# A change to a kernel

A Trainium2 kernel in raw Bass. Each change is traced through the code before it is run; then its result is given, and at the end why.

## The inputs

From the reference program:

~~~python
kernel_name = 'mk_conv_seq_d1_conv_nhwc768_r4_406329'
_drawn_inputs = setup_inputs
def setup_inputs(seed: int=0):
    np.random.seed(seed)
    _w = jnp.asarray
    def _rec_inputs():
        import jax
        import jax.numpy as jnp
        _gk = jax.random.key(seed)
        x = -0.0002221 + 1 * jax.random.normal(jax.random.fold_in(_gk, 1), (8, 16, 16, 192), jnp.float32)
        return x
    x = _rec_inputs()
    def _L0_conv_setup():
        import jax, jax.numpy as jnp
        import numpy as np
        B, H, W, C = (8, 16, 16, 192)
        HEADS = 12
        KD = C // HEADS
        WS = 14
        MLP_DIM = 768
        EPS = 1e-06
        def layer_norm(x, g, b):
            mu = jnp.mean(x, axis=-1, keepdims=True)
            var = jnp.var(x, axis=-1, keepdims=True)
            return (x - mu) * jax.lax.rsqrt(var + EPS) * g + b
        key = jax.random.key(seed)
        ks = jax.random.split(key, 10)
        s = 0.02
        return {'x': jax.random.normal(ks[0], (B, H, W, C), jnp.float32), 'ln1_g': jnp.ones((C,), jnp.float32), 'ln1_b': jnp.zeros((C,), jnp.float32), 'qkv_w': jax.random.normal(ks[1], (C, 3 * C), jnp.float32) * s, 'qkv_b': jnp.zeros((3 * C,), jnp.float32), 'proj_w': jax.random.normal(ks[2], (C, C), jnp.float32) * s, 'proj_b': jnp.zeros((C,), jnp.float32), 'rel_h': jax.random.normal(ks[3], (2 * WS - 1, KD), jnp.float32) * s, 'rel_w': jax.random.normal(ks[4], (2 * WS - 1, KD), jnp.float32) * s, 'ln2_g': jnp.ones((C,), jnp.float32), 'ln2_b': jnp.zeros((C,), jnp.float32), 'mlp_w1': jax.random.normal(ks[5], (C, MLP_DIM), jnp.float32) * s, 'mlp_b1': jnp.zeros((MLP_DIM,), jnp.float32), 'mlp_w2': jax.random.normal(ks[6], (MLP_DIM, C), jnp.float32) * s, 'mlp_b2': jnp.zeros((C,), jnp.float32)}
    _L0_conv_all = _L0_conv_setup()
    _L0_conv_in = {k: v for k, v in _L0_conv_all.items() if k in ('ln1_g', 'ln1_b', 'qkv_w', 'qkv_b', 'proj_w', 'proj_b', 'rel_h', 'rel_w', 'ln2_g', 'ln2_b', 'mlp_w1', 'mlp_b1', 'mlp_w2', 'mlp_b2')}
    del _L0_conv_all
    return {'x': x, 'L0_conv_ln1_g': _L0_conv_in['ln1_g'], 'L0_conv_ln1_b': _L0_conv_in['ln1_b'], 'L0_conv_qkv_w': _L0_conv_in['qkv_w'], 'L0_conv_qkv_b': _L0_conv_in['qkv_b'], 'L0_conv_proj_w': _L0_conv_in['proj_w'], 'L0_conv_proj_b': _L0_conv_in['proj_b'], 'L0_conv_rel_h': _L0_conv_in['rel_h'], 'L0_conv_rel_w': _L0_conv_in['rel_w'], 'L0_conv_ln2_g': _L0_conv_in['ln2_g'], 'L0_conv_ln2_b': _L0_conv_in['ln2_b'], 'L0_conv_mlp_w1': _L0_conv_in['mlp_w1'], 'L0_conv_mlp_b1': _L0_conv_in['mlp_b1'], 'L0_conv_mlp_w2': _L0_conv_in['mlp_w2'], 'L0_conv_mlp_b2': _L0_conv_in['mlp_b2']}
def setup_inputs(seed=0):
    import zlib
    import numpy as np
    out = dict(_drawn_inputs(seed))
    spreads = {'L0_conv_ln1_g': (1.0, 0.6),
     'L0_conv_ln1_b': (0.0, 0.8),
     'L0_conv_qkv_b': (0.0, 0.283),
     'L0_conv_proj_b': (0.0, 0.1),
     'L0_conv_ln2_g': (1.0, 0.6),
     'L0_conv_ln2_b': (0.0, 0.8),
     'L0_conv_mlp_b1': (0.0, 0.279),
     'L0_conv_mlp_b2': (0.0, 0.1)}
    factors = {'L0_conv_qkv_w': 6.735, 'L0_conv_rel_h': 8.0, 'L0_conv_rel_w': 8.0}
    for name, (base, spread) in spreads.items():
        noise = np.random.default_rng([zlib.crc32(name.encode()), seed]).standard_normal(out[name].shape)
        drawn = base * np.exp(spread * noise) if base else spread * noise
        out[name] = jnp.asarray(drawn.astype(out[name].dtype))
    for name, factor in factors.items():
        out[name] = (out[name] * factor).astype(out[name].dtype)
    return out
~~~

## The kernel

This version passes the check below. Parts that the changes do not touch are left out, as marked.

~~~python
from contextlib import ExitStack
import concourse.bass as bass
from concourse import mybir
F32 = mybir.dt.float32
F32R = mybir.dt.float32r
ACT = mybir.ActivationFunctionType
ALU = mybir.AluOpType
AX = mybir.AxisListType
B, H, W, C = 8, 16, 16, 192
HEADS = 12
KD = C // HEADS
WS = 14
MLP = 768
EPS = 1e-6
NIMG = H * W
T = B * NIMG
P = 128
NT = T // P
CHUNK = 512
NCH = T // CHUNK
WIN = WS * WS
HALF = WIN // 2
SIDE = WS * (W - WS)
REST = NIMG - WIN
MAIN = B * WIN
PAIR = 2 * REST
# ... lines 27 to 30 left out
R_MASK = R_BIAS + 4 * WS
R_MAX = R_MASK + 6
ROWS = R_MAX + 2
# ... lines 34 to 46 stand in the diff
    x_tiles = x.rearrange("b h w c -> (b h w) c").rearrange("(t p) c -> p t c", p=P)
    out_tiles = out.rearrange("b h w c -> (b h w) c").rearrange("(t p) c -> p t c", p=P)
    with ExitStack() as ctx:
        base = -(-nc.sbuf_base // 32) * 32
        def room(at, *tensors):
            placed = []
            for name, shape, *dt in tensors:
                placed.append(nc.alloc_sbuf_tensor_at(name, shape, dt[0] if dt else F32, offset=at))
                n = 4
                for k in shape[1:]:
                    n *= k
                at += -(-n // 32) * 32
            assert at <= nc.sbuf_usable_end, (at, nc.sbuf_usable_end)
            return at, placed
# ... lines 61 to 71 stand in the diff
        split, (hl0, hl1, hl2, bias8, bias4) = room(
            end, ("hl0", [P, 2, T]), ("hl1", [P, 2, KCOLS]), ("hl2", [P, 2, KCOLS]), ("bias8", [P, 2, 2, T]),
            ("bias4", [P, 2, T]))
# ... lines 75 to 85 stand in the diff
        _, (reld8, reld4) = room(split, ("reld8", [P, 2, 2 * WS - 1, A8]), ("reld4", [P, 2, 2 * WS - 1, HEADS - A8]))
        htw = (bias8[:, 0, 0], bias8[:, 1, 0])
# ... lines 88 to 95 stand in the diff
            "w_in", "rel_in", "rel_zero", "x0_in", "x1_in", "x2_in", "x3_in", "kst_in", "qst_in", "ops_const", "bs_ready", "v_ones",
            "var_ready", "std_ready", "rstd_ready", "xn_ready", "tp_done", "ht0_ready", "ht1_ready",
            "proj_done", "xf_ready", "hi_ready", "lo_ready", "bias_done", "bhi_ready", "blo_ready",
# ... lines 99 to 105 stand in the diff
        o_in = [s["o_in"], s["o_in1"]]
        const_in = [s["c0_in"], s["c1_in"], s["c2_in"]]
        x_in = [s["x0_in"], s["x1_in"], s["x2_in"], s["x3_in"]]
        G1A, B1A, G1B, B1B, G2A, B2A, G2B, B2B = range(8)
        BQKV = 8
        BM1 = 11
        SCL = 17
# ... lines 113 to 116 left out
        def bias_views(v):
            kind, b = v // 4, v % 4
            r0, r1 = (0, 112) if kind < 2 else (0, 56) if kind == 2 else (64, 120)
            bank = ps[r0:r1, 4 + v % 4, :].rearrange("p (j i t) -> p j i t", j=4, i=B)
# ... lines 121 to 132 left out
            if kind % 2 == 0:
                src = (bank[:, 0:n, :, 0:WS], bank[:, 0:n, :, WS:W], bank[:, 2:4])
# ... lines 135 to 141 stand in the diff
            def load_x(c):
                sp.dma_start(xt[:, c % 2], x_tiles[:, 4 * c:4 * c + 4, :]).then_inc(x_in[c], 16)
            load_x(0)
            sp.dma_start(ident[:], ident_in).then_inc(s["w_in"], 16)
            sp.dma_start(vec[:], vectors).then_inc(s["w_in"], 16)
# ... lines 147 to 165 left out
            def load_operands(h):
# ... lines 167 to 177 left out
                src = hl[tk][rk:rk + KD]
                sp.dma_start(k[0:2 * KD], src[:, 0:1].to_broadcast([KD, 2, KCOLS])).then_inc(sl, 16)
                sp.dma_start(k[2 * KD:R_BIAS], src[:, 1]).then_inc(sl, 16)
                if h == 0:
                    sp.wait_ge(s["bhi_ready"], 8)
                    sp.wait_ge(s["blo_ready"], 8)
                if h == A8:
                    sp.wait_ge(s["bhi_ready"], 16)
                    sp.wait_ge(s["blo_ready"], 16)
                for a_ in range(2):
                    if h < A8:
                        src = bias8[h:h + A8 * (WS - 1) + 1:A8, a_]
                    else:
# ... lines 191 to 207 stand in the diff
                sp.wait_ge(s["tp_done"], 2 * (c - 1))
# ... lines 209 to 211 left out
            load_operands(1)
# ... lines 213 to 237 stand in the diff
            sp.wait_ge(s["y_out"], 16 * (NT // 2))
        @block.gpsimd
        def _(pool):
            g = nc.gpsimd
            n_chain = [0]
            def after(ins):
                n_chain[0] += 1
                ins.then_inc(s["chain_pool"], 1)
                pool.wait_ge(s["chain_pool"], n_chain[0])
            def normalise(c):
                pool.wait_ge(x_in[c], 16)
                pool.wait_ge(s["rstd_ready"], c + 1)
                for k in range(4):
                    t = 4 * c + k
                    g.tensor_scalar(xt[:, c % 2, k], xt[:, c % 2, k], rstd[:, t:t + 1], nmr[:, t:t + 1],
                                    ALU.mult, ALU.add).then_inc(s["xn_ready"], 1)
# ... lines 254 to 276 left out
            def pads(m, n):
                b_ = bs[:, m:m + 1].to_broadcast([P, WIN])
                g.tensor_copy(hi[m][:, PADS:KCOLS].bitcast(F32R), b_).then_inc(s["pads_ready"], 1)
                pool.wait_ge(s["pads_ready"], 2 * n + 1)
                g.tensor_tensor(lo[m][:, PADS:KCOLS].bitcast(F32R), b_, hi[m][:, PADS:KCOLS],
                                ALU.subtract).then_inc(s["pads_ready"], 1)
# ... lines 283 to 295 stand in the diff
                    c = t // 4
                    pool.wait_ge(s["xn2_ready"], t + 1)
                    g.tensor_tensor(xres[:, 4 * c:4 * c + 4], xres[:, 4 * c:4 * c + 4],
                                    rb[:, 1:2].to_broadcast([P, 4, C]), ALU.add).then_inc(s["xb2_ready"], 1)
        @block.scalar
        def _(act):
# ... lines 302 to 305 left out
            def channels0(c):
                act.wait_ge(s["tp_done"], 2 * c + 1)
                a.activation(ht0[:, c * CHUNK:(c + 1) * CHUNK], ps[:, c % 2, :], ACT.Identity,
                             scale=vec[:, G1A:G1A + 1], bias=vec[:, B1A:B1A + 1]).then_inc(s["ht0_ready"], 1)
# ... lines 310 to 330 left out
            def shifts(h):
# ... lines 332 to 338 stand in the diff
                if h == 0 and gi == 0:
                    act.wait_ge(s["blo_ready"], 16)
                b0 = 2 + 2 * (n % 2)
                if gi < 4:
                    k = 4 * h + gi
                    if k >= 2:
                        act.wait_ge(s["pv_done"], 6 * ((k - 2) // 4) + (k - 2) % 4 + 1)
                    a.activation(pm[:, gi % 2], ps[0:HALF, b0:b0 + 2, 0:2 * WIN], ACT.Exp).then_inc(s["exp_done"], 1)
                elif gi == 4:
                    if h:
                        act.wait_ge(s["pv_done"], 6 * h)
# ... lines 350 to 381 stand in the diff
            n_chain = [0]
            def after(ins):
                n_chain[0] += 1
                ins.then_inc(s["chain_dve"], 1)
                dve.wait_ge(s["chain_dve"], n_chain[0])
# ... lines 387 to 393 left out
            def rstd_of(t0, t1):
                after(v_.reciprocal(rstd[:, t0:t1], std[:, t0:t1]))
                return v_.scalar_tensor_tensor(nmr[:, t0:t1], mv[:, t0:t1, 0], -1.0, rstd[:, t0:t1], ALU.mult, ALU.mult)
# ... lines 397 to 432 left out
                            v_.tensor_copy(o, i).then_inc(s["htw_ready"], 1)
# ... lines 434 to 455 left out
            for u in range(10):
                dve.wait_ge(s["v_done"], u + 1)
                n = HALF if u < 8 else PAIR
                src = ps[0:n, u % 4, 0:2 * C].rearrange("p (k h d) -> p k h d", k=2, h=HEADS)
                dst = v_main[:, 2 * u:2 * u + 2] if u < 8 else v_rest[:, 2 * (u - 8):2 * (u - 8) + 2]
# ... lines 461 to 464 left out
            for v in range(16):
                dve.wait_ge(s["bhi_ready"], v + 1)
                for src, high, low in bias_views(v):
# ... lines 468 to 484 stand in the diff
                n, p_ = nmax[:, h % 2], parts[:, h % 2]
                views = ((n[:, 0:2 * B], p_[:, 0:2 * B], p_[:, 2 * B:4 * B]),
# ... lines 487 to 492 left out
                o.then_inc(s["parts_ready"], 1)
            for h in range(HEADS):
# ... lines 495 to 564 stand in the diff
                pe.wait_ge(s["ht0_ready"], c + 1)
                pe.wait_ge(s["ht1_ready"], c + 1)
                for m in range(3):
# ... lines 568 to 570 left out
                    for k, (wt, ht) in enumerate(((wq0, ht0), (wq1, ht1))):
                        o = mm(ps[:, 4 + u % 4, :], wt[:, P * m:P * (m + 1)], ht[:, cols], start=(k == 0), stop=(k == 1))
                    o.then_inc(s["proj_done"], 1)
# ... lines 574 to 580 stand in the diff
            for u in range(10):
                if u < 4:
                    pe.wait_ge(s["ht0_ready"], NCH)
                    pe.wait_ge(s["ht1_ready"], NCH)
                if u == 0:
                    pe.wait_ge(s["htw_ready"], 2 * NCH + 4)
                if u >= 4:
                    pe.wait_ge(s["v_ready"], u - 3)
                for k in range(2):
                    n, c0 = (HALF, HALF * (2 * u + k)) if u < 8 else (PAIR, MAIN + PAIR * (2 * (u - 8) + k))
# ... lines 591 to 596 left out
            for v in range(16):
# ... lines 598 to 603 left out
                src = natural(xf0 if kind < 2 else xf2, 0, B)
                for j in range(4):
                    idx = 4 * b + j
                    shift0 = WS - 1 - idx % WS
                    r = src[:, :, idx, :] if kind in (0, 2) else src[:, :, :, idx]
                    o = mm(ps[part, 4 + v % 4, P * j:P * (j + 1)], table[:, shift0 * nh:(shift0 + WS) * nh], r,
# ... lines 610 to 625 stand in the diff
                        o = mm(ps[0:HALF, bank, WIN * t:WIN * (t + 1)],
                               q[0:R_MASK, WIN * n + HALF * t:WIN * n + HALF * (t + 1)],
                               kk[0:R_MASK, WIN * n:WIN * (n + 1)], start=True, stop=True)
                else:
                    c0 = MAIN + PAIR * (n - B)
                    mm(ps[0:PAIR, bank, 0:PAIR], q[0:R_MAX, c0:c0 + PAIR], kk[0:R_MAX, c0:c0 + PAIR], start=True, stop=True)
                    o = mm(ps[0:PAIR, bank, PAIR:PAIR + WIN], q[0:R_MAX, c0:c0 + PAIR], kk[0:R_MAX, PADS:KCOLS],
                           start=True, stop=True)
# ... lines 634 to 640 stand in the diff
                q, kk, b0 = qop[h % RING], kop[h % RING], 2 + 2 * (n % 2)
                if gi == 0:
                    pe.wait_ge(shift_in[h % 2], 32 * (h // 2 + 1))
                if n >= 2:
                    pe.wait_ge(s["exp_done"], n - 1)
                if h == 0 and gi < 2:
# ... lines 647 to 653 stand in the diff
                                   q[:, WIN * img:WIN * (img + 1)], start=True, stop=True)
# ... lines 655 to 658 left out
                else:
                    for p_ in range(NP):
                        c0 = MAIN + PAIR * p_
# ... lines 662 to 664 left out
            def sums(h, gi):
                pe.wait_ge(s["exp_done"], 6 * h + gi + 1)
                if gi == 0 and h:
                    pe.wait_ge(s["osb_ready"], 2 * h - 1)
                if gi == 4 and h:
                    pe.wait_ge(s["osb_ready"], 2 * h)
# ... lines 671 to 678 stand in the diff
                    for t in range(2):
                        for p_ in range(NP):
                            o = mm(ps[32 * p_:32 * p_ + VD, 7, 0:PAIR], v_pad[:, h, :],
                                   ppad[:, t, PAIR * p_:PAIR * (p_ + 1)], start=(t == 0), stop=False)
                else:
                    for p_ in range(NP):
# ... lines 685 to 744 stand in the diff
                    if u >= 2:
                        pe.wait_ge(s["y_ready"], u - 1)
# ... lines 747 to 758 stand in the diff
            second_layer(NCH - 1)
# ... lines 760 to 783 left out
    for n, (_, _, cls) in enumerate(cols[WIN:WIN + PAIR]):
        q[R_MASK + cls, 2 * WIN + n] = 1.0
    return k[R_BIAS:], q[R_MASK:]
def kernel(**inputs):
# ... lines 788 to 808 left out
    rows = np.zeros((3, C), np.float32)
# ... lines 810 to 823 stand in the diff
    args = {n: nc.dram_tensor(f"in_{n}", a.shape, _mybir.dt.from_np(a.dtype), kind="ExternalInput").ap()
# ... lines 825 to 829 left out
~~~

## The check

Each version is built for the chip and then run in the instruction-level simulator with its race detector on. The run must end, and the outputs must be finite and agree with the reference within bounds. A version can fail by a data race, a semaphore race, a deadlock, NaN or inf, wrong values, a read of memory that it has not written, or a refusal by the build. The simulator fills memory that was never written with NaN and refuses most reads of bytes that still belong to an earlier tile.

## Change 1, to the kernel above

~~~diff
--- before.py
+++ after.py
@@ -34,13 +34,15 @@
 MASKED = -1.0e30
 A8 = 8
 VD = KD + 1
-H0 = P // VD
-D0, D1 = VD * H0, VD * (HEADS - H0)
 QUAD = 2 * WIN + PAIR
 RING = 3
+LEAD = 7
 NMAX = 2 * (2 * B + NP)
 def natural(ap, img0, n):
     return ap[:, img0 * NIMG:(img0 + n) * NIMG].rearrange("p (i h w) -> p i h w", i=n, h=H)
+def images_of(group):
+    first = 4 * (group % 2) + group // 2
+    return first, first + 2
 def rest(ap):
     return ap[:, MAIN:T].rearrange("p (i t) -> p i t", i=B)
 def window_attention_block(nc, x, qkv_w, proj_w, mlp_w1, mlp_w2, vectors, rows, rel, kconst, qconst, selector, ident_in, out):
@@ -61,11 +63,11 @@
         def sem(name):
             return ctx.enter_context(nc.semaphore(name))
         ps = ctx.enter_context(nc.psum_tensor("ps", [P, 8, 512], F32))
-        end, (ident, vec, vbias, bs, stats, mv, var, std, rstd, nmr, nmax, parts, shift,
+        end, (ident, vec, vbias, bs, stats, mv, var, std, rstd, nmr, nmax, parts, shift, den,
               v_main, v_rest, v_pad, kst, qop0, qop1, kop0, kop1) = room(
             base, ("ident", [P, P]), ("vec", [P, 32]), ("vbias", [P, C]), ("bs", [P, 3]), ("stats", [P, NT, 6]),
             ("mv", [P, NT, 2]), ("var", [P, NT]), ("std", [P, NT]), ("rstd", [P, NT]), ("nmr", [P, NT]),
-            ("nmax", [PAIR, 2, NMAX // 2]), ("parts", [PAIR, 2, NMAX]), ("shift", [NMAX, 2, PAIR]),
+            ("nmax", [PAIR, 2, NMAX // 2]), ("parts", [PAIR, 2, NMAX]), ("shift", [NMAX, 2, PAIR]), ("den", [P, QUAD // 2]),
             ("v_main", [HALF, 2 * B, HEADS, VD]), ("v_rest", [PAIR, NP, HEADS, VD]),
             ("v_pad", [HALF, HEADS, VD]), ("kst", [ROWS, 512]), ("qop0", [ROWS, T], F32R), ("qop1", [ROWS, T], F32R),
             ("kop0", [ROWS, KCOLS], F32R), ("kop1", [ROWS, KCOLS], F32R))
@@ -75,11 +77,14 @@
         hl = (hl0, hl1, hl2)
         hi, lo = [a[:, 0] for a in hl], [a[:, 1] for a in hl]
         bias = (bias8[:, 0], bias8[:, 1], bias4)
-        late, (xres, xn2, h20, h21, gl, w10, w11, w2t, wp0, wp1, on0, rb, sel, rec) = room(
-            end, ("xres", [P, NT, C]), ("xn2", [P, NT, C]), ("h20", [P, T]), ("h21", [C - P, T]),
-            ("gl", [P, 2, 6, CHUNK]), ("w10", [P, MLP]), ("w11", [C - P, MLP]), ("w2t", [P, 6, C]), ("wp0", [D0, C]),
-            ("wp1", [D1, C]), ("on0", [P, T]), ("rb", [P, 2, C]), ("sel", [P, 2, P]), ("rec", [P, 2, 2, CHUNK]))
+        late, (xres, xn2, h2h, h2l, h2s, full0, full1, gl, w10, w10h, w10l, w11, w11s, w11l, w2t, wp0, wp1, on0, rb, sel) = room(
+            end, ("xres", [P, NT, C]), ("xn2", [P, NT, C]), ("h2h", [P, 2, CHUNK], F32R), ("h2l", [P, 2, CHUNK], F32R),
+            ("h2s", [P, 2, CHUNK], F32R), ("full0", [P, CHUNK]), ("full1", [C - P, CHUNK]),
+            ("gl", [P, 2, 6, CHUNK]), ("w10", [P, MLP]), ("w10h", [P, MLP], F32R), ("w10l", [P, MLP], F32R),
+            ("w11", [P, MLP]), ("w11s", [P, MLP], F32R), ("w11l", [C - P, MLP], F32R), ("w2t", [P, 6, C]),
+            ("wp0", [P, C]), ("wp1", [C - P, C]), ("on0", [P, T]), ("rb", [P, 2, C]), ("sel", [A8, P]))
         assert late <= split
+        gl_at = end + 2 * 4 * NT * C + 3 * 8 * CHUNK + 2 * 4 * CHUNK
         _, (xt, ht0, ht1, xf0, xf2, xf1, wq0, wq1, relc) = room(
             split, ("xt", [P, 2, 4, C]), ("ht0", [P, T]), ("ht1", [C - P, T]), ("xf0", [P, T]), ("xf2", [P, T]),
             ("xf1", [P, T]), ("wq0", [P, 3 * C]), ("wq1", [C - P, 3 * C]), ("relc", [P, 2, 2 * WS - 1]))
@@ -88,8 +93,9 @@
         _, (qop2, kop2, pm, ppad, prest, osb, ot0, ot1) = room(
             split, ("qop2", [ROWS, T], F32R), ("kop2", [ROWS, KCOLS], F32R), ("pm", [HALF, 2, 2, 2 * WIN]),
             ("ppad", [HALF, 2, B * REST]), ("prest", [PAIR, B * REST]), ("osb", [P, 2, QUAD]),
-            ("ot0", [P, T]), ("ot1", [P, T]))
-        _, (on1,) = room(split, ("on1", [P, T]))
+            ("ot0", [P, T]), ("ot1", [C - P, T]))
+        _, (on1,) = room(split, ("on1", [C - P, T]))
+        rd = nc.alloc_sbuf_tensor_at("rd", [A8, 2, T], F32, offset=gl_at)
         qop, kop = (qop0, qop1, qop2), (kop0, kop1, kop2)
         xf = (xf0, xf1, xf2)
         s = {n: sem(n) for n in (
@@ -99,7 +105,7 @@
             "v_done", "v_ready", "op_in", "op_in1", "op_in2", "s_done", "max_ready", "mt_done", "shift_ready", "shift_in", "shift_in1",
             "st_done", "exp_done", "pv_done", "osb_ready", "o_in", "o_in1", "psum_zero",
             "late_in", "rden_ready", "bc_done", "on_ready", "pr_done", "x2_ready", "st2_var", "st2_std", "st2_rstd", "xn2_ready",
-            "tp2_done", "h20_ready", "h21_ready", "m1_done", "gl_ready", "m2_done", "y_ready", "y_out", "chain_dve", "chain_pool", "xpb_ready", "parts_ready", "xb2_ready", "pads_ready", "c0_in", "c1_in", "c2_in", "reld_ready", "htw_ready",
+            "tp2_done", "h2h_ready", "h2l_ready", "w1_split", "m1_done", "gl_ready", "m2_done", "y_ready", "y_out", "chain_dve", "chain_pool", "xpb_ready", "parts_ready", "rd0_in", "rd1_in", "xb2_ready", "pads_ready", "c0_in", "c1_in", "c2_in", "reld_ready", "htw_ready",
         )}
         op_in = [s["op_in"], s["op_in1"], s["op_in2"]]
         shift_in = [s["shift_in"], s["shift_in1"]]
@@ -135,7 +141,14 @@
             else:
                 src = (bank[:, 0:n, :, 0:WS], bank[:, :, :, WS:H], bank[:, 2:4, :, 0:WS])
             return list(zip(src, places(0), places(1)))[:3 if b == 3 else 2]
+        def score_bank(h, n):
+            return (13 * h + n - (1 if 0 < h and n < 2 else 0)) % 2
+        def max_bank(h):
+            return (13 * h + (14 if h + 1 < HEADS else 12)) % 2
+        def spread_bank(k, j):
+            return (max_bank(HEADS - 1) + 1 + j) % 2
         N_OP = 6 * 16
+        N_LATE = 13 * 16
         block = ctx.enter_context(nc.Block())
         @block.sync
         def _(sp):
@@ -191,17 +204,13 @@
                         n, r0 = HEADS - A8, 64 * a_ + h - A8
                         src = bias4[r0:r0 + n * (WS - 1) + 1:n]
                     sp.dma_start(q[R_BIAS + 2 * WS * a_:R_BIAS + 2 * WS * (a_ + 1)], src).then_inc(sl, 16)
-            def load_shift(h):
-                q = qop[h % RING].bitcast(F32)[R_MAX:ROWS]
-                sp.wait_ge(s["shift_ready"], h + 1)
-                sp.dma_start(q[:, 0:MAIN], shift[0:4 * B, h % 2, 0:HALF]).then_inc(shift_in[h % 2], 16)
-                sp.dma_start(q[:, MAIN:T], shift[4 * B:NMAX, h % 2]).then_inc(shift_in[h % 2], 16)
             def store_heads_output(h):
                 sp.wait_ge(s["osb_ready"], 2 * (h + 1))
-                dst, r0 = (ot0, VD * h) if h < H0 else (ot1, VD * (h - H0))
+                sp.dma_start(den[8 * h:8 * (h + 1)], osb[KD:P:32, h % 2]).then_inc(o_in[h % 2], 16)
+                dst, r0 = (ot0, KD * h) if h < A8 else (ot1, KD * (h - A8))
                 for j in range(4):
-                    sp.dma_start(dst[r0:r0 + VD, QUAD * j:QUAD * (j + 1)],
-                                 osb[32 * j:32 * j + VD, h % 2]).then_inc(o_in[h % 2], 16)
+                    sp.dma_start(dst[r0:r0 + KD, QUAD * j:QUAD * (j + 1)],
+                                 osb[32 * j:32 * j + KD, h % 2]).then_inc(o_in[h % 2], 16)
             sp.wait_ge(s["kst_in"], 32)
             lay_constants(0)
             for c in range(2, NCH):
@@ -213,25 +222,28 @@
             sp.wait_ge(s["bhi_ready"], 16)
             sp.wait_ge(s["blo_ready"], 16)
             lay_constants(2)
-            load_shift(0)
             for h in range(HEADS):
                 if h + 2 < HEADS:
                     load_operands(h + 2)
-                if h + 1 < HEADS:
-                    load_shift(h + 1)
-                store_heads_output(h)
-                if h == HEADS - 2:
+                if h:
+                    store_heads_output(h - 1)
+                if h == HEADS - 3:
                     for r in range(RING):
                         sp.wait_ge(op_in[r], N_OP * (HEADS // RING))
+                    for dst, src in ((w10[:], mlp_w1[0:P]), (w11[0:C - P], mlp_w1[P:C]), (w11[C - P:P], mlp_w1[P:C]),
+                                     (sel[:], selector), (rb[:, 0], rows[1:2, :].to_broadcast([P, C])),
+                                     (rb[:, 1], rows[2:3, :].to_broadcast([P, C])),
+                                     (w2t[:], mlp_w2.rearrange("(m p) c -> p m c", p=P)),
+                                     (wp0[:], proj_w[0:P]), (wp1[:], proj_w[P:C])):
+                        sp.dma_start(dst, src).then_inc(s["late_in"], 16)
                     for t in range(0, NT, 4):
                         sp.dma_start(xres[:, t:t + 4], x_tiles[:, t:t + 4]).then_inc(s["late_in"], 16)
-                    for dst, src in ((w10[:], mlp_w1[0:P]), (w11[:], mlp_w1[P:C]),
-                                     (w2t[:], mlp_w2.rearrange("(m p) c -> p m c", p=P)),
-                                     (wp0[:], proj_w[0:D0]), (wp1[:], proj_w[D0:D0 + D1]),
-                                     (rb[:, 0], rows[1:2, :].to_broadcast([P, C])),
-                                     (rb[:, 1], rows[2:3, :].to_broadcast([P, C])),
-                                     (sel[:], selector)):
-                        sp.dma_start(dst, src).then_inc(s["late_in"], 16)
+                if h == HEADS - 1:
+                    sp.wait_ge(s["rden_ready"], 1)
+                    sp.dma_start(rd[:, 0], den[0:8 * A8]).then_inc(s["rd0_in"], 16)
+            store_heads_output(HEADS - 1)
+            sp.wait_ge(s["rden_ready"], 2)
+            sp.dma_start(rd[0:HEADS - A8, 1], den[8 * A8:8 * HEADS]).then_inc(s["rd1_in"], 16)
             for t in range(0, NT, 2):
                 sp.wait_ge(s["y_ready"], t // 2 + 1)
                 sp.dma_start(out_tiles[:, t:t + 2], xn2[:, t:t + 2]).then_inc(s["y_out"], 16)
@@ -283,13 +295,13 @@
             pads(1, 0)
             pads(2, 1)
             pool.wait_ge(s["pads_ready"], 4)
-            pool.wait_ge(s["late_in"], 12 * 16)
+            pool.wait_ge(s["late_in"], N_LATE)
             for c in range(NCH):
                 g.tensor_tensor(xres[:, 4 * c:4 * c + 4], xres[:, 4 * c:4 * c + 4],
                                 rb[:, 0:1].to_broadcast([P, 4, C]), ALU.add).then_inc(s["xpb_ready"], 1)
             for t in range(NT):
-                if t == 0:
-                    pool.wait_ge(s["st2_rstd"], 1)
+                if t % (NT // 2) == 0:
+                    pool.wait_ge(s["st2_rstd"], t // (NT // 2) + 1)
                 g.tensor_scalar(xn2[:, t], xres[:, t], rstd[:, t:t + 1], nmr[:, t:t + 1],
                                 ALU.mult, ALU.add).then_inc(s["xn2_ready"], 1)
                 if t % 4 == 3:
@@ -332,7 +344,11 @@
                 act.wait_ge(s["mt_done"], h + 1)
                 if h >= 2:
                     act.wait_ge(shift_in[h % 2], 32 * (h // 2))
-                a.copy(shift[:, h % 2].bitcast(F32R), ps[0:NMAX, 0, 0:PAIR]).then_inc(s["shift_ready"], 1)
+                a.copy(shift[:, h % 2].bitcast(F32R), ps[0:NMAX, max_bank(h), 0:PAIR]).then_inc(s["shift_ready"], 1)
+                act.wait_ge(s["shift_ready"], h + 1)
+                q = qop[h % RING].bitcast(F32)[R_MAX:ROWS]
+                act.dma_start(q[:, 0:MAIN], shift[0:4 * B, h % 2, 0:HALF]).then_inc(shift_in[h % 2], 16)
+                act.dma_start(q[:, MAIN:T], shift[4 * B:NMAX, h % 2]).then_inc(shift_in[h % 2], 16)
             def exp_group(h, gi):
                 n = 6 * h + gi
                 act.wait_ge(s["st_done"], n + 1)
@@ -350,32 +366,48 @@
                     a.activation(ppad[:], ps[0:HALF, b0:b0 + 2, 0:B * REST], ACT.Exp).then_inc(s["exp_done"], 1)
                 else:
                     a.activation(prest[:], ps[0:PAIR, b0, 0:B * REST], ACT.Exp).then_inc(s["exp_done"], 1)
-            def outputs(h):
+            def main_output(h):
                 if h >= 2:
-                    act.wait_ge(o_in[h % 2], 4 * 16 * (h // 2))
+                    act.wait_ge(o_in[h % 2], 5 * 16 * (h // 2))
+                act.wait_ge(s["pv_done"], 6 * h + 4)
+                a.copy(osb[:, h % 2, 0:2 * WIN], ps[:, 6, 0:2 * WIN]).then_inc(s["osb_ready"], 1)
+            def rest_output(h):
                 act.wait_ge(s["pv_done"], 6 * h + 6)
-                a.copy(osb[:, h % 2, 0:2 * WIN], ps[:, 6, 0:2 * WIN]).then_inc(s["osb_ready"], 1)
                 a.copy(osb[:, h % 2, 2 * WIN:QUAD], ps[:, 7, 0:PAIR]).then_inc(s["osb_ready"], 1)
             shifts(0)
             for h in range(HEADS):
                 for gi in range(6):
-                    if gi == 5 and h + 1 < HEADS:
+                    exp_group(h, gi)
+                    if gi == 0 and h:
+                        rest_output(h - 1)
+                    if gi == (13 - LEAD) // 2 and h + 1 < HEADS:
                         shifts(h + 1)
-                    exp_group(h, gi)
-                outputs(h)
-            act.wait_ge(s["st2_var"], 1)
-            a.activation(std[:], var[:], ACT.Sqrt).then_inc(s["st2_std"], 1)
+                main_output(h)
+            rest_output(HEADS - 1)
+            for k in range(2):
+                n = slice(NT // 2 * k, NT // 2 * (k + 1))
+                act.wait_ge(s["st2_var"], k + 1)
+                a.activation(std[:, n], var[:, n], ACT.Sqrt).then_inc(s["st2_std"], 1)
+            def second_channels(c):
+                if c >= 2:
+                    act.wait_ge(s["m1_done"], 6 * (c - 1))
+                act.wait_ge(s["tp2_done"], 2 * c + 1)
+                a.activation(h2h[:, c % 2], ps[:, 6 + c % 2, :], ACT.Identity,
+                             scale=vec[:, G2A:G2A + 1], bias=vec[:, B2A:B2A + 1]).then_inc(s["h2h_ready"], 1)
+                act.wait_ge(s["tp2_done"], 2 * c + 2)
+                a.activation(h2s[0:C - P, c % 2], ps[0:C - P, c % 2, :], ACT.Identity,
+                             scale=vec[0:C - P, G2B:G2B + 1], bias=vec[0:C - P, B2B:B2B + 1]).then_inc(s["h2h_ready"], 1)
+            second_channels(0)
             for c in range(NCH):
-                act.wait_ge(s["tp2_done"], 2 * c + 1)
-                a.activation(h20[:, c * CHUNK:(c + 1) * CHUNK], ps[:, c % 2, :], ACT.Identity,
-                             scale=vec[:, G2A:G2A + 1], bias=vec[:, B2A:B2A + 1]).then_inc(s["h20_ready"], 1)
                 for m in range(6):
                     n = 6 * c + m
                     act.wait_ge(s["m1_done"], n + 1)
                     if c >= 2 and m == 0:
                         act.wait_ge(s["m2_done"], 2 * (c - 1))
-                    a.activation(gl[:, c % 2, m], ps[:, 4 + n % 2, :], ACT.Gelu,
+                    a.activation(gl[:, c % 2, m], ps[:, 2 + n % 2, :], ACT.Gelu,
                                  bias=vec[:, BM1 + m:BM1 + m + 1]).then_inc(s["gl_ready"], 1)
+                    if m == 3 and c + 1 < NCH:
+                        second_channels(c + 1)
         @block.vector
         def _(dve):
             v_ = nc.vector
@@ -468,17 +500,17 @@
                     o = v_.tensor_tensor(low.bitcast(F32R), src, high, ALU.subtract)
                 o.then_inc(s["blo_ready"], 1)
             def maxima(h, n):
-                k = 12 * h + n
+                k, bank = 12 * h + n, score_bank(h, n)
                 dve.wait_ge(s["s_done"], k + 1)
                 if n == 0 and h >= 2:
                     dve.wait_ge(s["mt_done"], h - 1)
                 if n < B:
                     v_.tensor_reduce(nmax[0:HALF, h % 2, 2 * n:2 * n + 2],
-                                     ps[0:HALF, k % 2, 0:2 * WIN].rearrange("p (t k) -> p t k", t=2),
+                                     ps[0:HALF, bank, 0:2 * WIN].rearrange("p (t k) -> p t k", t=2),
                                      AX.X, ALU.max, negate=True).then_inc(s["max_ready"], 1)
                 else:
                     p_ = 2 * B + n - B
-                    v_.tensor_reduce(nmax[:, h % 2, p_:p_ + 1], ps[0:PAIR, k % 2, 0:PAIR + WIN],
+                    v_.tensor_reduce(nmax[:, h % 2, p_:p_ + 1], ps[0:PAIR, bank, 0:PAIR + WIN],
                                      AX.X, ALU.max, negate=True).then_inc(s["max_ready"], 1)
             def maxima_parts(h):
                 dve.wait_ge(s["max_ready"], 12 * (h + 1))
@@ -495,70 +527,99 @@
                 for n in range(12):
                     maxima(h, n)
                 maxima_parts(h)
+            dve.wait_ge(o_in[0], 5 * 16 * A8 // 2)
+            dve.wait_ge(o_in[1], 5 * 16 * A8 // 2)
+            v_.reciprocal(den[0:8 * A8], den[0:8 * A8]).then_inc(s["rden_ready"], 1)
+            dve.wait_ge(s["late_in"], N_LATE)
+            v_.tensor_copy(w10h[:], w10[:])
+            after(v_.tensor_copy(w11s[:], w11[:]))
+            v_.tensor_tensor(w10l[:], w10[:], w10h[:], ALU.subtract).then_inc(s["w1_split"], 1)
+            v_.tensor_tensor(w11l[:], w11[0:C - P], w11s[0:C - P], ALU.subtract).then_inc(s["w1_split"], 1)
             def tokens_of(ap, j):
-                n = natural(ap, 0, B)
-                return (n[:, j:j + 5:4, 0:WS, 0:WS], n[:, 2 * j:2 * j + 2, 0:WS, WS:W], n[:, 2 * j:2 * j + 2, WS:H, :])
+                n = natural(ap, 2 * j, 2)
+                return n[:, :, 0:WS, 0:WS], n[:, :, 0:WS, WS:W], n[:, :, WS:H, :]
             def in_quadrant(ap):
                 r = ap[:, 2 * WIN:QUAD].rearrange("p (i t) -> p i t", i=2)
                 return (ap[:, 0:2 * WIN].rearrange("p (i h w) -> p i h w", i=2, h=WS),
                         r[:, :, 0:SIDE].rearrange("p i (h w) -> p i h w", h=WS),
                         r[:, :, SIDE:REST].rearrange("p i (h w) -> p i h w", w=W))
-            for k in range(2):
-                dve.wait_ge(o_in[k], 4 * 16 * HEADS // 2)
+            def normalise(k, j):
+                dst, src, n = ((on0, ot0, P), (on1, ot1, C - P))[k]
+                dve.wait_ge(s["bc_done"], 4 * k + j + 1)
+                for d, x1, x2 in zip(tokens_of(dst[0:n], j), in_quadrant(src[0:n, QUAD * j:QUAD * (j + 1)]),
+                                     in_quadrant(ps[0:n, spread_bank(k, j), :])):
+                    o = v_.tensor_tensor(d, x1, x2, ALU.mult)
+                o.then_inc(s["on_ready"], 1)
             for j in range(4):
-                dve.wait_ge(s["bc_done"], j + 1)
-                for kc, n in ((0, D0), (1, D1)):
-                    o = v_.reciprocal(rec[0:n, j % 2, kc], ps[0:n, 2 * (j % 2) + kc, :])
+                normalise(0, j)
+            dve.wait_ge(o_in[0], 5 * 16 * HEADS // 2)
+            dve.wait_ge(o_in[1], 5 * 16 * HEADS // 2)
+            v_.reciprocal(den[8 * A8:8 * HEADS], den[8 * A8:8 * HEADS]).then_inc(s["rden_ready"], 1)
+            def residual(c):
+                for u in (2 * c, 2 * c + 1):
+                    dve.wait_ge(s["pr_done"], u + 1)
+                    dve.wait_ge(s["xpb_ready"], c + 1)
+                    v_.tensor_tensor(xres[:, 2 * u:2 * u + 2], ps[:, 2 + u % 4, 0:2 * C].rearrange("p (k c) -> p k c", k=2),
+                                     xres[:, 2 * u:2 * u + 2], ALU.add).then_inc(s["x2_ready"], 1)
+                for u in (2 * c, 2 * c + 1):
+                    dve.wait_ge(s["x2_ready"], u + 1)
+                    for t in (2 * u, 2 * u + 1):
+                        o = v_.bn_stats(stats[:, t], xres[:, t])
                 after(o)
-                for kc, (n, o_, src) in enumerate(((D0, on0, ot0), (D1, on1, ot1))):
-                    for d, x1, x2 in zip(tokens_of(o_[0:n], j), in_quadrant(src[0:n, QUAD * j:QUAD * (j + 1)]),
-                                         in_quadrant(rec[0:n, j % 2, kc])):
-                        o = v_.tensor_tensor(d, x1, x2, ALU.mult)
-                    o.then_inc(s["on_ready"], 1)
-            for u in range(NT // 2):
-                dve.wait_ge(s["pr_done"], u + 1)
-                dve.wait_ge(s["xpb_ready"], u // 2 + 1)
-                v_.tensor_tensor(xres[:, 2 * u:2 * u + 2], ps[:, 4 + u % 4, 0:2 * C].rearrange("p (k c) -> p k c", k=2),
-                                 xres[:, 2 * u:2 * u + 2], ALU.add).then_inc(s["x2_ready"], 1)
-                dve.wait_ge(s["x2_ready"], u + 1)
-                for t in (2 * u, 2 * u + 1):
-                    o = v_.bn_stats(stats[:, t], xres[:, t])
-            after(o)
-            for t in range(NT):
-                o = v_.bn_aggr(mv[:, t], stats[:, t])
-            after(o)
-            v_.tensor_scalar(var[:], mv[:, :, 1], EPS, None, ALU.add).then_inc(s["st2_var"], 1)
-            dve.wait_ge(s["st2_std"], 1)
-            rstd_of(0, NT).then_inc(s["st2_rstd"], 1)
-            def second_channels1(c):
+                for t in range(4 * c, 4 * c + 4):
+                    o = v_.bn_aggr(mv[:, t], stats[:, t])
+                if c % 2:
+                    after(o)
+                    n = slice(4 * c - 4, 4 * c + 4)
+                    v_.tensor_scalar(var[:, n], mv[:, n, 1], EPS, None, ALU.add).then_inc(s["st2_var"], 1)
+            def second_rstd(k):
+                dve.wait_ge(s["st2_std"], k + 1)
+                rstd_of(NT // 2 * k, NT // 2 * (k + 1)).then_inc(s["st2_rstd"], 1)
+            normalise(1, 0)
+            normalise(1, 1)
+            residual(0)
+            normalise(1, 2)
+            residual(1)
+            normalise(1, 3)
+            second_rstd(0)
+            residual(2)
+            residual(3)
+            second_rstd(1)
+            def second_channels_lo(c):
                 dve.wait_ge(s["tp2_done"], 2 * c + 2)
-                v_.tensor_scalar(h21[:, c * CHUNK:(c + 1) * CHUNK], ps[0:64, 2 + c % 2, :], vec[0:64, G2B:G2B + 1],
-                                 vec[0:64, B2B:B2B + 1], ALU.mult, ALU.add).then_inc(s["h21_ready"], 1)
+                v_.tensor_scalar(full0[:], ps[:, 6 + c % 2, :], vec[:, G2A:G2A + 1], vec[:, B2A:B2A + 1], ALU.mult, ALU.add)
+                after(v_.tensor_scalar(full1[:], ps[0:C - P, c % 2, :], vec[0:C - P, G2B:G2B + 1],
+                                       vec[0:C - P, B2B:B2B + 1], ALU.mult, ALU.add))
+                dve.wait_ge(s["h2h_ready"], 2 * c + 2)
+                if c >= 2:
+                    dve.wait_ge(s["m1_done"], 6 * (c - 1))
+                v_.tensor_tensor(h2l[:, c % 2], full0[:], h2h[:, c % 2], ALU.subtract).then_inc(s["h2l_ready"], 1)
+                v_.tensor_tensor(h2s[C - P:P, c % 2], full1[:], h2s[0:C - P, c % 2], ALU.subtract).then_inc(s["h2l_ready"], 1)
             def results(c):
                 for u in (2 * c, 2 * c + 1):
                     dve.wait_ge(s["m2_done"], u + 1)
                     dve.wait_ge(s["xb2_ready"], c + 1)
-                    v_.tensor_tensor(xn2[:, 2 * u:2 * u + 2], ps[:, 6 + u % 2, 0:2 * C].rearrange("p (k c) -> p k c", k=2),
+                    v_.tensor_tensor(xn2[:, 2 * u:2 * u + 2], ps[:, 4 + u % 2, 0:2 * C].rearrange("p (k c) -> p k c", k=2),
                                      xres[:, 2 * u:2 * u + 2], ALU.add).then_inc(s["y_ready"], 1)
-            second_channels1(0)
+            second_channels_lo(0)
             for c in range(NCH):
                 if c + 1 < NCH:
-                    second_channels1(c + 1)
+                    second_channels_lo(c + 1)
                 results(c)
         @block.tensor
         def _(pe):
             mm = nc.tensor.matmul
             pe.wait_ge(s["w_in"], 11 * 16)
-            def transposes(c, src, ready, done, evac0, evac1):
+            def transposes(c, src, ready, done, banks, evac, n):
                 pe.wait_ge(ready, 4 * (c + 1))
                 if c >= 2:
-                    pe.wait_ge(evac0, c - 1)
-                    pe.wait_ge(evac1, c - 1)
+                    for e in evac:
+                        pe.wait_ge(e, n * (c - 1))
                 for k in range(4):
-                    o = nc.tensor.transpose(ps[:, c % 2, P * k:P * (k + 1)], src(c, k)[:, 0:P], ident[:])
+                    o = nc.tensor.transpose(ps[:, banks[0] + c % 2, P * k:P * (k + 1)], src(c, k)[:, 0:P], ident[:])
                 o.then_inc(done, 1)
                 for k in range(4):
-                    o = nc.tensor.transpose(ps[0:64, 2 + c % 2, P * k:P * (k + 1)], src(c, k)[:, P:C], ident[:])
+                    o = nc.tensor.transpose(ps[0:64, banks[1] + c % 2, P * k:P * (k + 1)], src(c, k)[:, P:C], ident[:])
                 o.then_inc(done, 1)
             def project(c):
                 cols = slice(c * CHUNK, (c + 1) * CHUNK)
@@ -574,7 +635,7 @@
             def early_src(c, k):
                 return xt[:, c % 2, k]
             for c in range(NCH):
-                transposes(c, early_src, s["xn_ready"], s["tp_done"], s["ht0_ready"], s["ht1_ready"])
+                transposes(c, early_src, s["xn_ready"], s["tp_done"], (0, 2), (s["ht0_ready"], s["ht1_ready"]), 1)
                 if c:
                     project(c - 1)
             project(NCH - 1)
@@ -610,16 +671,18 @@
                            start=True, stop=True)
                 o.then_inc(s["bias_done"], 1)
             def score_piece(h, n):
-                k = 12 * h + n
-                q, kk, bank = qop[h % RING], kop[h % RING], k % 2
+                k, bank = 12 * h + n, score_bank(h, n)
+                q, kk = qop[h % RING], kop[h % RING]
                 if n == 0:
                     pe.wait_ge(op_in[h % RING], N_OP * (h // RING + 1))
                     pe.wait_ge(const_in[h % RING], 5 * 16)
                     if h == 0:
                         pe.wait_ge(s["v_ready"], 10)
-                    else:
-                        pe.wait_ge(s["shift_ready"], h)
-                if k >= 2:
+                if h and n == 2:
+                    pe.wait_ge(s["max_ready"], k)
+                elif h and n == 3:
+                    pe.wait_ge(s["shift_ready"], h)
+                elif k >= 2:
                     pe.wait_ge(s["max_ready"], k - 1)
                 if n < B:
                     for t in range(2):
@@ -634,7 +697,9 @@
                 o.then_inc(s["s_done"], 1)
             def max_rows(h):
                 pe.wait_ge(s["parts_ready"], h + 1)
-                nc.tensor.transpose(ps[0:NMAX, 0, 0:PAIR], parts[:, h % 2, :],
+                if h + 1 < HEADS:
+                    pe.wait_ge(s["max_ready"], 12 * (h + 1) + 1)
+                nc.tensor.transpose(ps[0:NMAX, max_bank(h), 0:PAIR], parts[:, h % 2, :],
                                     ident[0:PAIR, 0:PAIR]).then_inc(s["mt_done"], 1)
             def weights(h, gi):
                 n = 6 * h + gi
@@ -647,7 +712,7 @@
                     pe.wait_ge(s["blo_ready"], 16)
                 if gi < 4:
                     for i in range(2):
-                        img = 2 * gi + i
+                        img = images_of(gi)[i]
                         for t in range(2):
                             o = mm(ps[0:HALF, b0 + i, WIN * t:WIN * (t + 1)],
                                    kk[:, WIN * img + HALF * t:WIN * img + HALF * (t + 1)],
@@ -671,8 +736,8 @@
                 if gi < 4:
                     for t in range(2):
                         for i in range(2):
-                            img = 2 * gi + i
-                            r0, c0 = 32 * (img % 4), WIN * (img // 4)
+                            img = images_of(gi)[i]
+                            r0, c0 = 32 * (img // 2), WIN * (img % 2)
                             o = mm(ps[r0:r0 + VD, 6, c0:c0 + WIN], v_main[:, 2 * img + t, h, :],
                                    pm[:, gi % 2, i, WIN * t:WIN * (t + 1)], start=(t == 0), stop=(t == 1))
                 elif gi == 4:
@@ -685,60 +750,84 @@
                         o = mm(ps[32 * p_:32 * p_ + VD, 7, 0:PAIR], v_rest[:, p_, h, :],
                                prest[:, PAIR * p_:PAIR * (p_ + 1)], start=False, stop=True)
                 o.then_inc(s["pv_done"], 1)
-            plan = {0: (0, 1, 2), 1: (3, 4, 5), 2: (6, 7, 8, 9), 3: (10, 11)}
+            def spread(k, j):
+                n, heads = ((P, A8), (C - P, HEADS - A8))[k]
+                if j == 0:
+                    pe.wait_ge((s["rd0_in"], s["rd1_in"])[k], 16)
+                    pe.wait_ge(s["late_in"], N_LATE)
+                    pe.wait_ge(s["shift_ready"], HEADS)
+                if 4 * k + j >= 2:
+                    pe.wait_ge(s["on_ready"], 4 * k + j - 1)
+                mm(ps[0:n, spread_bank(k, j), :], sel[0:heads, 0:n], rd[0:heads, k, QUAD * j:QUAD * (j + 1)],
+                   start=True, stop=True).then_inc(s["bc_done"], 1)
+            def scores_for_maxima(g):
+                h, n = g // 12 + 1, g % 12
+                if h < HEADS:
+                    score_piece(h, n)
+                if n == 1 and h <= HEADS:
+                    max_rows(h - 1)
             for n in range(12):
                 score_piece(0, n)
-            max_rows(0)
+            for g in range(LEAD):
+                scores_for_maxima(g)
             for h in range(HEADS):
                 for gi in range(6):
+                    g = 12 * h + 2 * gi + LEAD
                     weights(h, gi)
-                    if h + 1 < HEADS:
-                        for n in plan.get(gi, ()):
-                            score_piece(h + 1, n)
-                        if gi == 4:
-                            max_rows(h + 1)
+                    scores_for_maxima(g)
                     if gi:
                         sums(h, gi - 1)
-                sums(h, 5)
-            for k in range(2):
-                pe.wait_ge(o_in[k], 4 * 16 * HEADS // 2)
-            pe.wait_ge(s["late_in"], 12 * 16)
-            pe.wait_ge(s["exp_done"], 6 * HEADS)
-            for j in range(4):
-                if j >= 2:
-                    pe.wait_ge(s["on_ready"], 2 * (j - 1))
-                for kc, (n, o_) in enumerate(((D0, ot0), (D1, ot1))):
-                    o = mm(ps[0:n, 2 * (j % 2) + kc, :], sel[0:n, kc, 0:n], o_[0:n, QUAD * j:QUAD * (j + 1)],
-                           start=True, stop=True)
-                o.then_inc(s["bc_done"], 1)
-            pe.wait_ge(s["on_ready"], 8)
-            pe.wait_ge(s["osb_ready"], 2 * HEADS)
-            for u in range(NT // 2):
-                if u >= 4:
-                    pe.wait_ge(s["x2_ready"], u - 3)
-                for k in range(2):
-                    t = 2 * u + k
-                    for kc, (o_, w_) in enumerate(((on0[0:D0], wp0), (on1[0:D1], wp1))):
-                        o = mm(ps[:, 4 + u % 4, C * k:C * (k + 1)], o_[:, P * t:P * (t + 1)], w_[:],
-                               start=(kc == 0), stop=(kc == 1))
-                o.then_inc(s["pr_done"], 1)
+                    elif h:
+                        sums(h - 1, 5)
+                    scores_for_maxima(g + 1)
+                    if h == HEADS - 1 and gi in (1, 2, 3, 4):
+                        spread(0, gi - 1)
+            sums(HEADS - 1, 5)
+            def projection(c):
+                for u in (2 * c, 2 * c + 1):
+                    if u == 0:
+                        pe.wait_ge(s["exp_done"], 6 * HEADS)
+                    if u >= 4:
+                        pe.wait_ge(s["x2_ready"], u - 3)
+                    pe.wait_ge(s["on_ready"], 4 + c + 1)
+                    for k in range(2):
+                        t = 2 * u + k
+                        for kc, (o_, w_) in enumerate(((on0, wp0), (on1, wp1))):
+                            o = mm(ps[:, 2 + u % 4, C * k:C * (k + 1)], o_[:, P * t:P * (t + 1)], w_[:],
+                                   start=(kc == 0), stop=(kc == 1))
+                    o.then_inc(s["pr_done"], 1)
+            spread(1, 0)
+            spread(1, 1)
+            projection(0)
+            spread(1, 2)
+            projection(1)
+            spread(1, 3)
+            projection(2)
+            projection(3)
             def late_src(c, k):
                 return xn2[:, 4 * c + k]
             def second_transposes(c):
-                transposes(c, late_src, s["xn2_ready"], s["tp2_done"], s["h20_ready"], s["h21_ready"])
-            second_transposes(0)
-            pe.wait_ge(s["x2_ready"], NT // 2)
+                if c == 0:
+                    pe.wait_ge(s["osb_ready"], 2 * HEADS)
+                    pe.wait_ge(s["on_ready"], 8)
+                transposes(c, late_src, s["xn2_ready"], s["tp2_done"], (6, 0), (s["h2h_ready"], s["h2l_ready"]), 2)
             def hidden(c):
-                pe.wait_ge(s["h20_ready"], c + 1)
-                pe.wait_ge(s["h21_ready"], c + 1)
+                pe.wait_ge(s["h2h_ready"], 2 * (c + 1))
+                pe.wait_ge(s["h2l_ready"], 2 * (c + 1))
                 for m in range(6):
                     n = 6 * c + m
+                    if n == 0:
+                        pe.wait_ge(s["w1_split"], 2)
+                        pe.wait_ge(s["x2_ready"], NT // 2)
                     if n >= 2:
                         pe.wait_ge(s["gl_ready"], n - 1)
-                    for kc, (wt, ht) in enumerate(((w10, h20), (w11, h21))):
-                        o = mm(ps[:, 4 + n % 2, :], wt[:, P * m:P * (m + 1)], ht[:, c * CHUNK:(c + 1) * CHUNK],
-                               start=(kc == 0), stop=(kc == 1))
+                    terms = ((w10h, h2h[:, c % 2]), (w10l, h2h[:, c % 2]), (w10h, h2l[:, c % 2]),
+                             (w11s, h2s[:, c % 2]), (w11l, h2s[0:C - P, c % 2]))
+                    for i, (wt, ht) in enumerate(terms):
+                        o = mm(ps[:, 2 + n % 2, :], wt[:, P * m:P * (m + 1)], ht, start=(i == 0), stop=(i == 4))
                     o.then_inc(s["m1_done"], 1)
+                    if m == 2 and c + 1 < NCH:
+                        second_transposes(c + 1)
             def second_layer(c):
                 pe.wait_ge(s["gl_ready"], 6 * (c + 1))
                 for u in (2 * c, 2 * c + 1):
@@ -747,12 +836,11 @@
                     for k in range(2):
                         t = 2 * (u % 2) + k
                         for m in range(6):
-                            o = mm(ps[:, 6 + u % 2, C * k:C * (k + 1)], gl[:, c % 2, m, P * t:P * (t + 1)], w2t[:, m],
+                            o = mm(ps[:, 4 + u % 2, C * k:C * (k + 1)], gl[:, c % 2, m, P * t:P * (t + 1)], w2t[:, m],
                                    start=(m == 0), stop=(m == 5))
                     o.then_inc(s["m2_done"], 1)
+            second_transposes(0)
             for c in range(NCH):
-                if c + 1 < NCH:
-                    second_transposes(c + 1)
                 hidden(c)
                 if c:
                     second_layer(c - 1)
@@ -810,14 +898,11 @@
     rows[0] = i["qkv_b"][2 * C:]
     rows[1] = i["proj_b"]
     rows[2] = i["mlp_b2"]
-    proj = np.zeros((HEADS, VD, C), np.float32)
-    proj[:, :KD] = i["proj_w"].reshape(HEADS, KD, C)
-    selector = np.zeros((P, 2, P), np.float32)
-    for h in range(HEADS):
-        r = VD * (h % H0)
-        selector[r + KD, h // H0, r:r + VD] = 1.0
+    selector = np.zeros((A8, P), np.float32)
+    for h in range(A8):
+        selector[h, KD * h:KD * (h + 1)] = 1.0
     rel = np.ascontiguousarray(np.stack([i["rel_h"][::-1].T, i["rel_w"][::-1].T], axis=1))
-    arrays = {"x": i["x"], "qkv_w": i["qkv_w"], "proj_w": proj.reshape(D0 + D1, C), "selector": selector, "mlp_w1": i["mlp_w1"], "mlp_w2": i["mlp_w2"],
+    arrays = {"x": i["x"], "qkv_w": i["qkv_w"], "proj_w": i["proj_w"], "selector": selector, "mlp_w1": i["mlp_w1"], "mlp_w2": i["mlp_w2"],
               "vectors": vectors, "rows": rows, "rel": rel, "kconst": kconst, "qconst": qconst,
               "ident_in": np.eye(P, dtype=np.float32)}
     nc = _bacc.Bacc("TRN2", target_bir_lowering=False, num_devices=1)
~~~

### Trace

1. Hunks in order.
- Constants: H0, D0, D1 go; LEAD=7 and `images_of` arrive.
- SBUF: `den` added; late region rebuilt; `rd` laid over `gl`; `ot1`, `on1` cut to 64 rows.
- Semaphores: rd0_in, rd1_in, h2h_ready, h2l_ready, w1_split.
- Banks: `score_bank`, `max_bank`, `spread_bank`; N_LATE=208.
- SP: load_shift removed, den store, earlier late loads, two rd loads.
- Pool: N_LATE, st2_rstd in two halves.
- ACT: shift DMAs, split outputs, second_channels.
- DVE: maxima banks, reciprocals, weight split, normalise, residual, second_channels_lo.
- PE: transposes, score waits, max_rows, image order, spread, projection, five-term hidden layer. Host: selector, proj_w.

2. Space. Persistent part with T=2048, QUAD=512 and KCOLS=2244 (the PADS line is left out): the small tensors through shift 3648, den 1024, v_main 13056, v_rest 3264, v_pad 832, kst 2048, qop 16384, kop 17984. Sum 58240. The split area is 16384+2·17952+32768+16384=101440. The late list is 36864 (xres, xn2, three h2) + 4096 + gl 24576 + w1 18432 + w2t 4608 + wp 1536 + on0 8192 + rb 1536 + sel 512 = 100352, so `assert late <= split` holds. The largest tenant above split is xt..relc, 51936; total base+211616. The Trainium skill's SBUF page leaves about 208 KiB, 212992. That leaves 1376 bytes for base, whose value is not printed; a small base fits.

3. Does `gl_at` hit gl? It is 2·12288 + 3·4096 + 2·2048 past end, which is gl's place. rd is 16384 of gl's 24576 bytes. GELU writes follow m1_done, and PE finishes its spreads first. Closed.

4. Denominators. osb rows 16,48,80,112 hold 4×512 values; `den[8 * h:8 * (h + 1)]` is 8×256. Read as rows of 2048, 64 partitions fill rd[:,0] and 32 fill rd[0:4,1]. Unequal shapes with equal counts already serve the shift copy (32×98 to 2×1568). Head h takes 5·16 on o_in[h%2]. DVE waits for 320 on each parity, heads 0..7; head 8 cannot add before `act.wait_ge(o_in[h % 2], 5 * 16 * (h // 2))` has seen 320. Closed.

5. Images: groups give (0,2),(4,6),(1,3),(5,7). Row 32·(img//2), column 196·(img%2): each group's two images are in different quadrants, so start flags do not clear an open group. Quadrant j holds images 2j,2j+1; rest pairs and `natural(ap, 2 * j, 2)` agree. Projection c reads tokens 512c.., exactly normalise(1,c), guarded by on_ready 5+c.

6. Score banks. Head 1: n0 bank 0, n1 bank 1, max(0) bank 0, n2 bank 1, n3 bank 0, n11 bank 0. Head 2: n0 bank 1, n1 bank 0, max(1) bank 1, n2 bank 0. Head 11: n11 bank 0, max(11) bank 1. n2 reuses n1's bank and waits for max_ready k; n3 reuses the max bank and waits for shift_ready h; max_rows reuses n0's bank and waits for 12(h+1)+1. Other pieces reuse k−2 and wait for k−1. All covered.

7. Does the lead deadlock? In head h, gi=3 gives g=12h+13: score_piece(h+2,1), then max_rows(h+1). ACT calls shifts(h+1) after exp(h,3), whose scores PE issued just before. Piece n=3 comes at gi=4, after weights(h,4), and waits for that shift. At g=12h+12, score_piece(h+2,0) needs load_operands(h+2); SP does it at the start of iteration h. Its slot wait is in left-out lines, but the old reader, head h−1, is already finished on PE. No cycle in what is printed.

8. Shift DMA from ACT: the rows in qop[h%3] were last read by weights(h−3), ahead of max_rows(h) on PE, and mt_done orders ACT behind that. The copy's completion is waited on through shift_ready h+1. Reuse of shift waits for 32·(h//2). Constants are ordered by const_in before the scores. Closed.

9. Outputs: main_output(h) waits for pv_done 6h+4, rest_output(h) for 6h+6 after exp(h+1,0); PE issues sums(h,5) after weights(h+1,0). osb_ready is 2h+1 then 2h+2; the PE waits 2h−1 and 2h for the next head fit. prest is safe through gi=4's wait for 6h.

10. Spread. max_bank(11)=1, so banks run 0,1,0,1. Bank 0's last maximum precedes rden_ready; bank 1 needs shift_ready 12. spread(0,0) at head 11, gi=1 needs store(10), osb_ready 22: rest_output(10) comes after exp(11,0), with sums(10,5) issued at gi=0. Reachable. The late loads number 9+4=13, matching N_LATE, and follow the op_in waits. spread(1,0) waits for on_ready 3, the reader of bank 0. on1 overlies qop2, whose last PE reads precede spread(1,0).

11. Residual interleave: projection(2) needs x2_ready 1 and 2, projection(3) needs 3 and 4; residual(0) and (1) come before normalise(1,3). u=0 waits for exp_done 72 before taking bank 2. `after(o)` precedes bn_aggr's reads and var's. Pool's two halves wait for st2_rstd 1 and 2.

12. Hidden layer algebra: w10h·h2h + w10l·h2h + w10h·h2l, then w11s over [hi;lo], then w11l·hi. Only low·low is dropped. w11's two halves both come by DMA. F32R operands are written as F32R by ACT or DVE. The subtraction into h2s[64:128] has both SBUF inputs starting in quadrant 0. Transpose banks 6/7 and 0/1 wait for osb_ready 24 and on_ready 8; hidden banks 2/3 wait for x2_ready 8, which also frees 4/5.

13. Slots: full0 is single. DVE's write for c=1 waits for tp2_done 4, issued by PE in hidden(0) after h2l_ready 2, so the earlier read is ordered. h2h, h2l and h2s reuse waits for m1_done 6(c−1). hidden(c) m=5 waits for gl_ready 6c+4, which ACT reaches before second_channels(c+1). No cycle.

14. Suspicion: ACT reads `ps[:, 6 + c % 2, :]` after tp2_done 2c+1 and DVE reads it after 2c+2, with `h2h_ready` waited on only after both DVE reads. Bank c%2 is alike. No line orders the reads. The PSUM page says that on silicon even read against read in one bank and quadrant raises a collision. These are two reads, no bytes change, and a race on data needs a writer; whether the detector counts this pair is not settled by the printed text. It stays open as the one real candidate for B.

15. Weighing: counts, banks and ordering of every write close, and no hang or wrong value was found. The riskiest access is the paired ACT/DVE read of banks 6/7 and 0/1; their overwriting is closed by the h2h_ready and h2l_ready waits in `transposes`, but their overlap is not. Space is next, with about 1.3 KiB left. The forecast is a pass, with a bank conflict report as the main alternative.

Verdict before the run: it passes the check (chance of passing: 70 in 100).

### Result

The version failed with a data race.

~~~text
PsumBankConflict: PSUM bank conflict (core 0): DVE READ(ps) and the earlier Activation READ(ps) both use PSUM bank 6, partitions 0-31, and nothing orders them: the earlier instruction is Activation instruction #191 and engine DVE is only synchronized with Activation instructions through #190.
Prior Instruction I-887 : ACT Activation wait:S[tp2_done]>=1 out=[dt.float32r@h2h_78_set:[[1024, 128], [1, 512]]] in=[dt.float32@ps_set+3072:[[4096, 128], [1, 512]], dt.float32@vec_50_set+5:[[32, 128], [1, 1]], dt.float32@vec_50_set+4:[[32, 128], [1, 1]], 0] func=ActivationFunctionType.Identity  update:S[h2h_ready]++1
Current Instruction I-1669 : DVE TensorScalarPtr wait:S[tp2_done]>=2 out=[dt.float32@full0_81_set:[[512, 128], [1, 512]]] in=[dt.float32@ps_set+3072:[[4096, 128], [1, 512]], dt.float32@vec_50_set+4:[[32, 128], [1, 1]], dt.float32@vec_50_set+5:[[32, 128], [1, 1]]] op0=AluOpType.mult reverse0=False op1=AluOpType.add reverse1=False apply_transpose=False is_tensor_scalar_addr=False is_scalar_tensor_tensor=False is_tensor_tensor_scan=False negate_second_output=False 
~~~

## Trying a fix

Step 14 already found this. ACT #191 (I-887) is the `h2h` activation on bank 6. DVE's `full0` read (I-1669) waits only for `tp2_done` >= 2. `h2h_ready` is awaited after both DVE reads, so banks 7 and 0/1 have the same gap. That wait must come before them.

~~~diff
--- before.py
+++ after.py
@@ -588,8 +588,8 @@
             def second_channels_lo(c):
                 dve.wait_ge(s["tp2_done"], 2 * c + 2)
+                dve.wait_ge(s["h2h_ready"], 2 * c + 2)
                 v_.tensor_scalar(full0[:], ps[:, 6 + c % 2, :], vec[:, G2A:G2A + 1], vec[:, B2A:B2A + 1], ALU.mult, ALU.add)
                 after(v_.tensor_scalar(full1[:], ps[0:C - P, c % 2, :], vec[0:C - P, G2B:G2B + 1],
                                        vec[0:C - P, B2B:B2B + 1], ALU.mult, ALU.add))
-                dve.wait_ge(s["h2h_ready"], 2 * c + 2)
                 if c >= 2:
                     dve.wait_ge(s["m1_done"], 6 * (c - 1))
~~~

Count 2c+2 on `h2h_ready` means both ACT reads of chunk c are complete, so the DVE reads of banks 6/7 and 0/1 follow them. The next ACT read of each bank follows a transpose that waits for `h2l_ready`. The wait is only moved within one function, and ACT needs nothing from DVE's chunk c to reach it, so no cycle appears. Counts and space are unchanged. The remaining risk is a later fault, in the hidden layer or the numerics, that this report hid. Chance of passing: 86 in 100.

The patched version passed the check.

The run confirms that holding both vector reads until `h2h_ready` 2c+2 orders them behind the scalar reads; it was not run on a chip. The patch cures the fault for banks 6/7 and 0/1. It orders slightly more than needed: 2c+1 would free the `full0` read, and the `tp2_done` wait kept ahead of it is already implied.

## Why change 1 failed

The deciding rule is in the Trainium skill's PSUM page: two engines in one bank and quadrant at once conflict, even read against read. Before the change separate banks protected these reads: the scalar engine used `c % 2` and the vector engine `2 + c % 2`. The page measured such colliding reads as mostly returning wrong data, so a chip can be harmed whenever they overlap, and nothing in the changed code keeps them apart.

The trace in hindsight. Step 14 reached the exact pair and then misjudged it. It argued that "a race on data needs a writer" and left the detector's view open, although the PSUM page that it cited says that reads against reads collide. With no line ordering the two reads, the conflict was real on that rule alone, and the trace had what it needed to forecast a failure.

Step 15 ranked this unclosed conflict below a pass, although it rightly said that the waits in `transposes` close overwriting and not overlap. A comparison with the kernel before the change would have settled the weight of the point: the hi/lo split gave each of these banks a second reader. The patched version passed with only the vector engine's wait added earlier and its later copy removed, so no second fault showed behind the first.

To carry over. When a change makes a second engine read a PSUM bank that had one reader, look for waits that order one read after the other, directly or through another engine; a shared wait on the producer does not order them, and unordered reads by two engines in one bank and quadrant are a conflict.
